# A change to a kernel

A Trainium2 kernel in Tile. Each change is traced through the code before it is run; then its result is given, and at the end why.

## The inputs

The reference program's inputs, by name, type and shape:

~~~text
x: float32 [4, 64, 128, 128]
L0_conv_in_proj_w: float32 [256, 64]
L0_conv_conv_w: float32 [128, 4]
L0_conv_conv_b: float32 [128]
L0_conv_x_proj_w: float32 [36, 128]
L0_conv_dt_proj_w: float32 [128, 4]
L0_conv_dt_proj_b: float32 [128]
L0_conv_A_log: float32 [128, 16]
L0_conv_D: float32 [128]
L0_conv_out_proj_w: float32 [64, 128]
L0_conv_proj_w: float32 [64, 64]
L0_conv_proj_b: float32 [64]
L0_conv_ln_g: float32 [64]
L0_conv_ln_b: float32 [64]
L1_conv_w1: float32 [8, 8, 8]
L1_conv_b1: float32 [8, 8]
L1_conv_w2: float32 [8, 8, 8]
L1_conv_b2: float32 [8, 8]
L2_conv_conv1_w: float32 [64, 64, 3, 3]
L2_conv_conv1_b: float32 [64]
L2_conv_bn1_g: float32 [64]
L2_conv_bn1_b: float32 [64]
L2_conv_bn1_m: float32 [64]
L2_conv_bn1_v: float32 [64]
L2_conv_conv2_w: float32 [64, 64, 3, 3]
L2_conv_conv2_b: float32 [64]
L2_conv_bn2_g: float32 [64]
L2_conv_bn2_b: float32 [64]
L2_conv_bn2_m: float32 [64]
L2_conv_bn2_v: float32 [64]
L2_conv_eca_w: float32 [1, 1, 3]
L3_conv_conv1_w: float32 [64, 64, 3, 3]
L3_conv_conv1_b: float32 [64]
L3_conv_conv2_w: float32 [64, 64, 3, 3]
L3_conv_conv2_b: float32 [64]
L3_conv_ln1_w: float32 [64]
L3_conv_ln1_b: float32 [64]
L3_conv_ln2_w: float32 [64]
L3_conv_ln2_b: float32 [64]
L3_conv_in_proj_w: float32 [256, 64]
L3_conv_conv1d_w: float32 [128, 1, 4]
L3_conv_conv1d_b: float32 [128]
L3_conv_x_proj_w: float32 [132, 128]
L3_conv_dt_proj_w: float32 [128, 4]
L3_conv_dt_proj_b: float32 [128]
L3_conv_A_log: float32 [128, 64]
L3_conv_D_param: float32 [128]
L3_conv_out_proj_w: float32 [64, 128]
L3_conv_fc1_w: float32 [256, 64]
L3_conv_fc1_b: float32 [256]
L3_conv_dw_w: float32 [256, 1, 3, 3]
L3_conv_dw_b: float32 [256]
L3_conv_fc2_w: float32 [64, 256]
L3_conv_fc2_b: float32 [64]
~~~

## The kernel

This version passes the check below.

~~~python
import math
from contextlib import ExitStack
import numpy as np
import concourse.bass as bass
import concourse.tile as tile
from concourse import mybir
from concourse._compat import with_exitstack
F32 = mybir.dt.float32
AF = mybir.ActivationFunctionType
ALU = mybir.AluOpType
AX = mybir.AxisListType
PSUM = bass.MemoryType.PSUM
DRAM = bass.MemoryType.DRAM
P = 128
B, C, HH, WW = 4, 64, 128, 128
HW = HH * WW
TC = 1024
NH = TC // 512
DI = 128
NUM, SIZE = 4, 32
NQ, DD = 4, 32
ND = DI // DD
SET6 = "natural_log_exp_and_others"
G = 16
NS_SIGN, NS_INV, N_SQUARE = 44, 36, 12
RTOL = 10.0 * 128 * 2.0 ** -23
LAMBD = 0.01
def _const_table():
    eye = np.eye(P)
    half = np.kron(np.eye(2), np.ones((C, C)))
    j2 = half / C
    c = np.arange(P)
    shift = [half * (c[:, None] - c[None, :] + 1 == k) for k in range(3)]
    p8, p16, p32 = np.arange(8), np.arange(16), np.arange(32)
    zak = np.kron(np.exp(-2j * np.pi * np.outer(p8, p8) / 8), np.eye(16))
    perm = np.kron(np.eye(8), np.eye(16)[(-p16) % 16])
    ang = 2 * np.pi * np.outer(p16, p16) / 16
    hart = np.kron(np.eye(8), np.cos(ang) + np.sin(ang))
    back = np.einsum(
        "pm,rn->prmn",
        np.exp(-2j * np.pi * np.outer(p8, p8) / 8) / np.sqrt(8.0),
        np.exp(-1j * ang),
    ).reshape(P, P) / (16.0 * np.sqrt(8.0))
    back = np.concatenate([back, back], axis=1)
    k32 = 2 * np.pi * np.outer(p32, p32) / 32
    cos, sin = np.tile(np.cos(k32), (4, 1)), np.tile(np.sin(k32), (4, 1))
    n, y = c[:, None] // SIZE, c[None, :] // SIZE
    dist = (SIZE * ((y - n) % NUM) + c[None, :] % SIZE - P / 2.0) ** 2
    side = np.arange(64, P + 1)[None, :]
    parts = {
        "eye": eye,
        "cent": eye - j2,
        "j2": j2,
        "sh0": shift[0],
        "sh1": shift[1],
        "sh2": shift[2],
        "zre": zak.real,
        "zim": zak.imag,
        "perm": perm,
        "hart": hart,
        "bre": back.real,
        "bim": -back.imag,
        "cos": cos,
        "nsin": -sin,
        "sin": sin,
        "cps": cos + sin,
        "smc": sin - cos,
        "cms": cos - sin,
        "dist": dist,
        "kcol": ((c - P / 2.0) ** 2)[:, None],
        "iarea": np.repeat(1.0 / (side * side), P, axis=0),
        "ones": np.ones((P, P)),
        "sel": np.tile(np.eye(DD), (NQ, 1)),
        "neye": -eye,
    }
    off, at = {}, 0
    for k, v in parts.items():
        off[k] = (at, at + v.shape[1])
        at += v.shape[1]
    return np.concatenate(list(parts.values()), axis=1).astype(np.float32), off
_CONST, _OFF = _const_table()
def _halves(ap, t0):
    return [ap[:, t0 + 512 * h : t0 + 512 * (h + 1)] for h in range(NH)]
class _Consts:
    def __init__(self, nc, pool, cst):
        w = _CONST.shape[1]
        self.t = pool.tile([P, w], F32, name="cst")
        nc.sync.dma_start(self.t, cst)
    def __getattr__(self, k):
        a, b = _OFF[k]
        return self.t[:, a:b]
def _dup(nc, pool, ap, name, eng=None):
    t = pool.tile([P, ap.shape[1]], F32, name=name)
    for h in range(2):
        (eng or nc.sync).dma_start(t[64 * h : 64 * (h + 1)], ap)
    return t
def _rstd(nc, out, in_, eps):
    nc.scalar.activation(out, in_, AF.Ln, bias=eps)
    nc.scalar.activation(out, out, AF.Exp, scale=-0.5)
class _Mamba:
    def __init__(self, ctx, tc, K, nst, w):
        nc = self.nc = tc.nc
        self.K, self.nst, self.ng = K, nst, nst // NQ
        cp = self.cp = ctx.enter_context(tc.tile_pool(name="mc", bufs=1))
        self.wp = ctx.enter_context(tc.tile_pool(name="mw", bufs=2))
        self.dram = ctx.enter_context(tc.tile_pool(name="md", bufs=2, space=DRAM))
        self.bp = ctx.enter_context(tc.tile_pool(name="mb", bufs=1, space=PSUM))
        self.misc = ctx.enter_context(tc.tile_pool(name="mm", bufs=2, space=PSUM))
        wx = _dup(nc, cp, w["in_wT"][:, :DI], "wx")
        self.taps = []
        for k in range(2):
            cw = cp.tile([P, DI], F32, name=f"cw{k}")
            for h in range(2):
                nc.sync.dma_start(
                    cw[64 * h : 64 * (h + 1)],
                    w["conv_wT"][2 * k + h : 2 * k + h + 1, :].to_broadcast([64, DI]),
                )
            tap = cp.tile([P, DI], F32, name=f"tap{k}")
            nc.vector.tensor_mul(tap, wx, cw)
            self.taps.append(tap)
        self.wz = cp.tile([P, DI], F32, name="wz")
        nc.vector.memset(self.wz, 0.0)
        nc.sync.dma_start(self.wz[64:], w["in_wT"][:, DI:])
        wbc = cp.tile([P, 2 * nst], F32, name="wbc")
        nc.sync.dma_start(wbc, w["xp_bcT"])
        self.spread = cp.tile([P, 2 * self.ng, NQ, DD], F32, name="spread")
        nc.vector.tensor_copy(
            self.spread.rearrange("p g q e -> p (g q) e"), wbc.unsqueeze(2).to_broadcast([P, 2 * nst, DD])
        )
        xpd = cp.tile([4, DI], F32, name="xpd")
        nc.sync.dma_start(xpd, w["xp_dt"])
        dtw = cp.tile([4, DI], F32, name="dtw")
        nc.sync.dma_start(dtw, w["dt_wT"])
        pm = self.pm()
        nc.tensor.matmul(pm[:, :DI], xpd, dtw, start=True, stop=True)
        self.wdt = cp.tile([P, DI], F32, name="wdt")
        nc.vector.tensor_copy(self.wdt, pm[:, :DI])
        cols = {}
        for k in ("conv_b", "dt_b", "D"):
            cols[k] = cp.tile([P, 1], F32, name=f"col_{k}")
            nc.sync.dma_start(cols[k], w[k])
        self.conv_b, self.dt_b = cols["conv_b"], cols["dt_b"]
        self.dD = cp.tile([P, P], F32, name="dD")
        nc.vector.tensor_scalar(self.dD, K.eye, cols["D"], None, ALU.mult)
        self.A = cp.tile([P, ND, self.ng], F32, name="A")
        with nc.allow_non_contiguous_dma(reason="the states on the partitions"):
            for q in range(NQ):
                for j in range(ND):
                    nc.sync.dma_start(
                        self.A[DD * q : DD * (q + 1), j, :],
                        w["A_log"][DD * j : DD * (j + 1), :].rearrange("e (g q) -> e g q", q=NQ)[:, :, q],
                    )
        nc.scalar.activation(self.A, self.A, AF.Exp)
        nc.vector.tensor_scalar_mul(self.A, self.A, -1.0)
        self.state = cp.tile([P, ND, self.ng], F32, name="state")
    def pm(self):
        return self.misc.tile([P, 512], F32, name="pm", tag="pm")
    def mm(self, pairs):
        pm = self.pm()
        for i, (l, r) in enumerate(pairs):
            self.nc.tensor.matmul(pm, l, r, start=i == 0, stop=i == len(pairs) - 1)
        return pm
    def t(self, name, bufs=None, w=TC):
        return self.wp.tile([P, w], F32, name=name, tag=name, bufs=bufs)
    def prepare(self, c, S, before_silu=None):
        nc, K = self.nc, self.K
        cols = [slice(512 * h, 512 * (h + 1)) for h in range(NH)]
        xc, sz = c["xc"], c["sz"] = self.t("xc"), self.t("sz")
        for h in range(NH):
            a = 512 * h
            pm = self.mm([(self.taps[0], S[:, a : a + 512]), (self.taps[1], S[:, a + 2 : a + 514])])
            nc.scalar.activation(xc[:, cols[h]], pm, AF.Identity, bias=self.conv_b)
            yield
        for h in range(NH):
            pm = self.mm([(self.wz, S[:, 512 * h + 2 : 512 * h + 514])])
            nc.scalar.copy(sz[:, cols[h]], pm)
            yield
        if before_silu:
            before_silu()
        nc.scalar.activation(xc, xc, AF.Silu)
        nc.scalar.activation(sz, sz, AF.Silu)
        nc.scalar.preload_act_table_set(SET6)
        yield
        pos, e, l, u = (self.t(k, 1) for k in ("pos", "e", "l", "u"))
        for h in range(NH):
            pm = self.mm([(self.wdt, xc[:, cols[h]])])
            nc.scalar.activation(e[:, cols[h]], pm, AF.Abs, bias=self.dt_b)
            nc.scalar.activation(pos[:, cols[h]], pm, AF.Relu, bias=self.dt_b)
            yield
        nc.scalar.activation(e, e, AF.Exp, scale=-1.0)
        nc.scalar.activation(l, e, AF.Ln, bias=1.0)
        nc.gpsimd.tensor_scalar(u, e, 1.0, 1.0, ALU.add, ALU.subtract)
        yield
        for h in range(NH):
            k = cols[h]
            pm = self.mm([(K.eye, e[:, k]), (K.neye, u[:, k]), (K.eye, l[:, k]), (K.eye, pos[:, k])])
            nc.scalar.copy(l[:, k], pm)
            yield
        d2 = self.dram.tile([2, DI, TC], F32, name="d2", tag="d2")
        nc.sync.dma_start(d2[0], l)
        nc.gpsimd.tensor_mul(u, l, xc)
        nc.sync.dma_start(d2[1], u)
        yield
        c["dl"], c["du"] = [], []
        for j in range(ND):
            for i, (k, bufs) in enumerate((("dl", 6), ("du", 6))):
                t = self.t(k, bufs)
                nc.sync.dma_start(
                    t, d2[i, DD * j : DD * (j + 1), :].unsqueeze(0).to_broadcast([NQ, DD, TC])
                )
                c[k].append(t)
        yield
    def _spread(self, k, xc, out):
        for h in range(NH):
            self.nc.tensor.matmul(
                out(h),
                self.spread[:, k].rearrange("p q e -> p (q e)"),
                xc[:, 512 * h : 512 * (h + 1)],
                start=True,
                stop=True,
            )
    def _C(self, c, g):
        cb = self.t("cb", 2)
        for h in range(NH):
            pm = self.mm([(self.spread[:, self.ng + g].rearrange("p q e -> p (q e)"), c["xc"][:, 512 * h : 512 * (h + 1)])])
            self.nc.scalar.copy(cb[:, 512 * h : 512 * (h + 1)], pm)
        return cb
    def _B(self, c, g):
        b = self.bp.tile([P, TC], F32, name="bb", tag="bb")
        self._spread(g, c["xc"], lambda h: b[:, 512 * h : 512 * (h + 1)])
        return b
    def _sums(self, c, g, hcs):
        nc, K = self.nc, self.K
        cols = [slice(512 * h, 512 * (h + 1)) for h in range(NH)]
        if g == 0:
            c["y"] = self.bp.tile([P, TC], F32, name="y", tag="y")
        for k in cols:
            if g == 0:
                for j in range(ND):
                    e = slice(DD * j, DD * (j + 1))
                    nc.tensor.matmul(c["y"][e, k], self.dD[:, e], c["xc"][:, k], start=True, stop=False)
            for j, hc in enumerate(hcs):
                nc.tensor.matmul(
                    c["y"][DD * j : DD * (j + 1), k], K.sel, hc[:, k], start=False, stop=g == self.ng - 1
                )
    def run(self, chunks, ahead, behind):
        nc = self.nc
        for c in chunks[:1]:
            for _ in ahead(c):
                pass
        owed = None
        for i, c in enumerate(chunks):
            if c.get("reset"):
                nc.gpsimd.memset(self.state, 0.0)
            def pieces():
                if i:
                    yield from behind(chunks[i - 1])
                if i + 1 < len(chunks):
                    yield from ahead(chunks[i + 1])
            side = pieces()
            b, cb = self._B(c, 0), self._C(c, 0)
            n = 0
            for g in range(self.ng):
                hcs = []
                nxt = None
                for j in range(ND):
                    da = self.t("da", 3)
                    nc.scalar.activation(da, c["dl"][j], AF.Exp, scale=self.A[:, j, g : g + 1])
                    bx = self.bp.tile([P, TC], F32, name="bx", tag="bx")
                    nc.vector.tensor_mul(bx, c["du"][j], b)
                    if j == ND - 1 and g + 1 < self.ng:
                        b = self._B(c, g + 1)
                    hs = self.t("hs", 7)
                    st = self.state[:, j, g : g + 1]
                    nc.vector.tensor_tensor_scan(hs, da, bx, st, ALU.mult, ALU.add)
                    nc.gpsimd.tensor_copy(st, hs[:, TC - 1 : TC])
                    nc.gpsimd.tensor_mul(hs, hs, cb)
                    hcs.append(hs)
                    if j == 0 and owed:
                        self._sums(*owed)
                    if j == 1 and g + 1 < self.ng:
                        nxt = self._C(c, g + 1)
                    n += 1
                    if n > 1:
                        for _ in range(self.per):
                            next(side, None)
                owed = c, g, hcs
                cb = nxt
            for _ in side:
                pass
        self._sums(*owed)
        for _ in behind(chunks[-1]):
            pass
    def gated(self, c):
        yg = self.t("yg", 1)
        self.nc.vector.tensor_mul(yg, c["y"], c["sz"])
        return yg
    def project(self, wT, y, plus=None):
        pm = self.pm()
        for h in range(NH):
            rows = slice(64 * h, 64 * (h + 1))
            if plus is not None:
                self.nc.tensor.matmul(pm[rows], self.K.eye[:, rows], plus, start=True, stop=False)
            self.nc.tensor.matmul(
                pm[rows], wT, y[:, 512 * h : 512 * (h + 1)], start=plus is None, stop=True
            )
        return pm
    def rstd(self, sq, eps):
        pv = self.mm([(self.K.j2, sq)])
        _rstd(self.nc, sq, pv, eps)
@with_exitstack
def layer0(ctx, tc, K, w, x, x1):
    nc = tc.nc
    m = _Mamba(ctx, tc, K, 16, w)
    m.per = 2
    cp, wp = m.cp, m.wp
    eps = cp.tile([P, 1], F32, name="eps")
    nc.vector.memset(eps, 1e-5)
    pw = cp.tile([64, 64], F32, name="pw")
    nc.sync.dma_start(pw, w["proj_w"])
    ow = cp.tile([64, DI], F32, name="ow")
    nc.sync.dma_start(ow, w["out_w"])
    pb = cp.tile([64, 1], F32, name="pb")
    nc.sync.dma_start(pb, w["proj_b"])
    pm = m.pm()
    nc.tensor.matmul(pm[:64, :64], pw, K.cent[:64, :64], start=True, stop=True)
    m1 = cp.tile([64, 64], F32, name="m1")
    nc.vector.tensor_copy(m1, pm[:64, :64])
    pm = m.pm()
    nc.tensor.matmul(pm[:, :64], ow, m1, start=True, stop=True)
    woT = cp.tile([P, 64], F32, name="woT")
    nc.vector.tensor_copy(woT, pm[:, :64])
    cent2 = cp.tile([64, P], F32, name="cent2")
    for h in range(2):
        nc.vector.tensor_copy(cent2[:, 64 * h : 64 * (h + 1)], K.cent[:64, :64])
    pm = m.pm()
    nc.tensor.matmul(pm[:, :1], cent2, pb, start=True, stop=True)
    ob = cp.tile([P, 1], F32, name="ob")
    nc.vector.tensor_copy(ob, pm[:, :1])
    lng = _dup(nc, cp, w["ln_g"], "lng")
    lnb = _dup(nc, cp, w["ln_b"], "lnb")
    finish = []
    def flush():
        while finish:
            finish.pop()()
    def ahead(c):
        b, t0 = c["at"]
        S = m.t("S", 2, TC + 2)
        for h, back in ((0, 3), (1, 2)):
            rows = S[64 * h : 64 * (h + 1)]
            lead = min(back, max(0, back - t0))
            if lead:
                if b:
                    nc.sync.dma_start(rows[:, :lead], x[b - 1, :, HW - lead :])
                else:
                    nc.gpsimd.memset(rows[:, :lead], 0.0)
            nc.sync.dma_start(rows[:, lead:], x[b, :, t0 - back + lead : t0 - back + TC + 2])
        c["res"] = m.t("res", 2, 512)
        for h, src in enumerate(_halves(x[b], t0)):
            nc.sync.dma_start(c["res"][64 * h : 64 * (h + 1)], src)
        yield from m.prepare(c, S, flush)
    def behind(c):
        yg = m.gated(c)
        yield
        pm = m.project(woT, yg)
        pc = m.t("pc", 2, 512)
        nc.scalar.activation(pc, pm, AF.Identity, bias=ob)
        o = m.t("o", 2, 512)
        nc.scalar.activation(o, pm, AF.Square, bias=ob)
        yield
        m.rstd(o, eps)
        yield
        nc.gpsimd.tensor_mul(o, pc, o)
        yield
        def last():
            nc.scalar.activation(o, o, AF.Silu, scale=lng, bias=lnb)
            nc.gpsimd.tensor_add(o, o, c["res"])
            b, t0 = c["at"]
            for h, dst in enumerate(_halves(x1[b], t0)):
                nc.sync.dma_start(dst, o[64 * h : 64 * (h + 1)])
        finish.append(last)
    chunks = [{"at": divmod(i * TC, HW), "reset": i == 0} for i in range(B * HW // TC)]
    m.run(chunks, ahead, behind)
    flush()
def _gradients(ctx, tc, K, x1, out):
    nc = tc.nc
    R = 32
    with tc.tile_pool(name="sob", bufs=2) as sp, tc.tile_pool(name="sobc", bufs=1) as sc, tc.tile_pool(
        name="sobp", bufs=1, space=PSUM
    ) as pp:
        best = sc.tile([P, B, HH // R], F32, name="best")
        for b in range(B):
            img = x1[b].rearrange("c (h r w) -> (c h) r w", h=2, w=C)
            for k in range(HH // R):
                r0 = k * R
                X = sp.tile([P, R + 2, C + 2], F32, name="X", tag="X")
                lo, hi = max(r0 - 1, 0), min(r0 + R + 1, HH)
                at = lo - (r0 - 1)
                nc.gpsimd.memset(X[:, :, 0:1], 0.0)
                nc.gpsimd.memset(X[:, :, C + 1 : C + 2], 0.0)
                if at:
                    nc.gpsimd.memset(X[:, 0:1, :], 0.0)
                if hi < r0 + R + 1:
                    nc.gpsimd.memset(X[:, R + 1 : R + 2, :], 0.0)
                nc.sync.dma_start(X[:, at : at + hi - lo, 1 : C + 1], img[:, lo:hi, :])
                up, mid, dn = X[:, 0:R, :], X[:, 1 : R + 1, :], X[:, 2 : R + 2, :]
                v = sp.tile([P, R, C + 2], F32, name="v", tag="v")
                nc.gpsimd.tensor_add(v, up, dn)
                nc.vector.scalar_tensor_tensor(v, mid, 2.0, v, ALU.mult, ALU.add)
                d = sp.tile([P, R, C + 2], F32, name="d", tag="d")
                nc.gpsimd.tensor_sub(d, dn, up)
                gx = sp.tile([P, R, C], F32, name="gx", tag="gx")
                nc.vector.tensor_sub(gx, v[:, :, 2:], v[:, :, :C])
                gy = sp.tile([P, R, C], F32, name="gy", tag="gy")
                nc.vector.tensor_add(gy, d[:, :, 2:], d[:, :, :C])
                nc.vector.scalar_tensor_tensor(gy, d[:, :, 1 : C + 1], 2.0, gy, ALU.mult, ALU.add)
                nc.scalar.activation(gx, gx, AF.Abs)
                nc.scalar.activation(gy, gy, AF.Abs)
                nc.gpsimd.tensor_add(gx, gx, gy)
                nc.vector.tensor_reduce(best[:, b, k : k + 1], gx, AX.XY, ALU.max)
        top = sc.tile([P, B], F32, name="top")
        nc.vector.tensor_reduce(top, best, AX.X, ALU.max)
        pt = pp.tile([B, P], F32, name="pt")
        nc.tensor.transpose(pt, top, K.eye)
        bmax = sc.tile([B, 1], F32, name="bmax")
        nc.vector.tensor_reduce(bmax, pt, AX.X, ALU.max)
        po = pp.tile([P, 1], F32, name="po")
        nc.tensor.matmul(po, K.ones[:B, :], bmax, start=True, stop=True)
        nc.vector.tensor_scalar_mul(out, po, 1.0 / B)
def _dual_window(tc, K, lm, nscale, r4):
    nc = tc.nc
    with ExitStack() as ctx:
        cp = ctx.enter_context(tc.tile_pool(name="dw", bufs=1))
        ip = ctx.enter_context(tc.tile_pool(name="dwi", bufs=2))
        pp = ctx.enter_context(tc.tile_pool(name="dwp", bufs=2, space=PSUM))
        ps1 = ctx.enter_context(tc.tile_pool(name="dws", bufs=2, space=PSUM))
        def col(name, n=1):
            return cp.tile([P, n], F32, name=name)
        def small(n):
            return ps1.tile([P, 8], F32, name="sm", tag="sm")[:, :n]
        win = col("win")
        nc.scalar.activation(win, K.kcol, AF.Exp, scale=nscale)
        pz = small(2)
        nc.tensor.matmul(pz[:, 0:1], K.zre, win, start=True, stop=True)
        nc.tensor.matmul(pz[:, 1:2], K.zim, win, start=True, stop=True)
        z = col("z", 2)
        nc.vector.tensor_copy(z, pz)
        z2 = col("z2", 2)
        nc.vector.tensor_mul(z2, z, z)
        d = col("d")
        nc.vector.tensor_add(d, z2[:, 0:1], z2[:, 1:2])
        nc.vector.tensor_scalar_max(d, d, 1e-30)
        nc.scalar.activation(d, d, AF.Sqrt)
        rd = col("rd")
        nc.vector.reciprocal(rd, d)
        ph = col("ph", 2)
        nc.vector.tensor_scalar(ph, z, rd, None, ALU.mult)
        nc.vector.tensor_scalar_mul(ph[:, 1:2], ph[:, 1:2], -1.0)
        pr = small(2)
        nc.tensor.matmul(pr, K.perm, ph, start=True, stop=True)
        ev, od = col("ev", 2), col("od", 2)
        nc.vector.tensor_add(ev, ph, pr)
        nc.vector.tensor_sub(od, ph, pr)
        c = col("c", 2)
        nc.vector.tensor_sub(c[:, 0:1], ev[:, 0:1], od[:, 1:2])
        nc.vector.tensor_add(c[:, 1:2], ev[:, 1:2], od[:, 0:1])
        nc.vector.tensor_scalar_mul(c, c, 0.5)
        km = cp.tile([P, P], F32, name="km")
        nc.vector.tensor_scalar(km, K.hart, d, None, ALU.mult)
        pk = pp.tile([P, 2, P], F32, name="pk", tag="pk")
        nc.tensor.transpose(pk[:, 0, :], km, K.eye)
        nc.vector.tensor_scalar(km, pk[:, 0, :], d, None, ALU.mult)
        k2 = cp.tile([P, P], F32, name="k2")
        pw = km
        for i in range(N_SQUARE):
            scr = ip.tile([P, P], F32, name="scr", tag="scr")
            s = ip.tile([P, 1], F32, name="s", tag="s")
            nc.scalar.activation(scr, pw, AF.Square, accum_out=s)
            pk = pp.tile([P, 2, P], F32, name="pk", tag="pk")
            nc.tensor.matmul(pk[:, 0, :], pw, pw, start=True, stop=True)
            pt = small(1)
            nc.tensor.matmul(pt, K.ones, s, start=True, stop=True)
            rs = ip.tile([P, 1], F32, name="rs", tag="rs")
            nc.vector.reciprocal(rs, pt)
            if i == 0:
                nc.vector.tensor_copy(k2, pk[:, 0, :])
            pw = ip.tile([P, P], F32, name="pw", tag="pw")
            nc.vector.tensor_scalar(pw, pk[:, 0, :], rs, None, ALU.mult)
        tr = col("tr", 2)
        for i, o in enumerate((k2, K.eye)):
            scr = ip.tile([P, P], F32, name="scr", tag="scr")
            nc.vector.tensor_mul(scr, pw, o)
            nc.vector.tensor_reduce(tr[:, i : i + 1], scr, AX.X, ALU.add)
        pt = small(2)
        nc.tensor.matmul(pt, K.ones, tr, start=True, stop=True)
        rn = col("rn")
        rt = col("rt")
        nc.vector.reciprocal(rt, pt[:, 1:2])
        nc.vector.tensor_mul(rn, rt, pt[:, 0:1])
        nc.scalar.activation(rn, rn, AF.Sqrt)
        nc.vector.tensor_scalar_mul(rn, rn, 1.001)
        nc.vector.reciprocal(rn, rn)
        nc.vector.tensor_scalar(km, km, rn, None, ALU.mult)
        tau = RTOL / 1.001
        i75 = cp.tile([P, 2, P], F32, name="i75")
        X = ip.tile([P, 2, P], F32, name="X", tag="X")
        for i, sg in enumerate((tau, -tau)):
            nc.vector.tensor_scalar_mul(i75[:, i, :], K.eye, 0.75)
            nc.vector.scalar_tensor_tensor(X[:, i, :], K.eye, sg, km, ALU.mult, ALU.add)
        for _ in range(NS_SIGN):
            py = pp.tile([P, 2, P], F32, name="pk", tag="pk")
            for i in range(2):
                nc.tensor.matmul(py[:, i, :], X[:, i, :], X[:, i, :], start=True, stop=True)
            Z = ip.tile([P, 2, P], F32, name="Z", tag="Z")
            nc.vector.scalar_tensor_tensor(Z, py, -0.25, i75, ALU.mult, ALU.add)
            px = pp.tile([P, 2, P], F32, name="pk", tag="pk")
            for i in range(2):
                nc.tensor.matmul(px[:, i, :], X[:, i, :], Z[:, i, :], start=True, stop=False)
                nc.tensor.matmul(px[:, i, :], Z[:, i, :], X[:, i, :], start=False, stop=True)
            X = ip.tile([P, 2, P], F32, name="X", tag="X")
            nc.vector.tensor_copy(X, px)
        pi, qi = cp.tile([P, P], F32, name="pi"), cp.tile([P, P], F32, name="qi")
        nc.vector.tensor_sub(qi, X[:, 0, :], X[:, 1, :])
        nc.vector.tensor_scalar_mul(qi, qi, 0.5)
        nc.vector.tensor_sub(pi, K.eye, qi)
        pk = pp.tile([P, 2, P], F32, name="pk", tag="pk")
        nc.tensor.matmul(pk[:, 0, :], km, pi, start=True, stop=False)
        nc.tensor.matmul(pk[:, 0, :], pi, km, start=False, stop=True)
        A = cp.tile([P, P], F32, name="A")
        nc.vector.scalar_tensor_tensor(A, pk[:, 0, :], 0.5, qi, ALU.mult, ALU.add)
        X = A
        for _ in range(NS_INV):
            py = pp.tile([P, 2, P], F32, name="pk", tag="pk")
            nc.tensor.matmul(py[:, 0, :], A, X, start=True, stop=True)
            Z = ip.tile([P, P], F32, name="Zi", tag="Zi")
            nc.vector.scalar_tensor_tensor(Z, py[:, 0, :], -0.5, K.eye, ALU.mult, ALU.add)
            px = pp.tile([P, 2, P], F32, name="pk", tag="pk")
            nc.tensor.matmul(px[:, 0, :], X, Z, start=True, stop=False)
            nc.tensor.matmul(px[:, 0, :], Z, X, start=False, stop=True)
            X = ip.tile([P, P], F32, name="Xi", tag="Xi")
            nc.vector.tensor_copy(X, px[:, 0, :])
        pu = small(2)
        nc.tensor.matmul(pu, pi, c, start=True, stop=True)
        nc.vector.tensor_copy(c, pu)
        pu = small(2)
        nc.tensor.matmul(pu, X, c, start=True, stop=True)
        fac = col("fac")
        nc.vector.tensor_scalar(fac, lm, -0.125, 0.5 * math.log(5.0) - 0.25 * math.log(2.0), ALU.mult, ALU.add)
        nc.scalar.activation(fac, fac, AF.Exp)
        nc.vector.tensor_mul(fac, fac, rn)
        nc.vector.tensor_mul(fac, fac, d)
        v = col("v", 2)
        nc.vector.tensor_scalar(v, pu, fac, None, ALU.mult)
        pr4 = small(NUM)
        for m in range(NUM):
            a = P - SIZE * m
            nc.tensor.matmul(pr4[:, m : m + 1], K.bre[:, a : a + P], v[:, 0:1], start=True, stop=False)
            nc.tensor.matmul(pr4[:, m : m + 1], K.bim[:, a : a + P], v[:, 1:2], start=False, stop=True)
        nc.vector.tensor_copy(r4, pr4)
@with_exitstack
def layer1(ctx, tc, K, w, x1, x2):
    nc = tc.nc
    cp = ctx.enter_context(tc.tile_pool(name="l1c", bufs=1))
    mg = cp.tile([P, 1], F32, name="mg")
    _gradients(ctx, tc, K, x1, mg)
    lm = cp.tile([P, 1], F32, name="lm")
    nc.scalar.activation(lm, mg, AF.Ln, scale=20.0 / (HH * WW))
    nscale = cp.tile([P, 1], F32, name="nscale")
    nc.scalar.activation(nscale, lm, AF.Exp, scale=0.5)
    nc.vector.tensor_scalar_mul(nscale, nscale, -math.pi / 25.0)
    amp = cp.tile([P, 1], F32, name="amp")
    nc.vector.tensor_scalar(amp, lm, 0.125, 0.25 * math.log(2.0) - 0.5 * math.log(5.0), ALU.mult, ALU.add)
    nc.scalar.activation(amp, amp, AF.Exp)
    r4 = cp.tile([P, NUM], F32, name="r4")
    _dual_window(tc, K, lm, nscale, r4)
    def outer(name, col_, tab):
        t = cp.tile([P, NUM, SIZE], F32, name=name)
        nc.vector.tensor_mul(
            t, tab.unsqueeze(1).to_broadcast([P, NUM, SIZE]), col_.unsqueeze(2).to_broadcast([P, NUM, SIZE])
        )
        return t
    fa = cp.tile([P, 2, NUM, SIZE], F32, name="fa")
    fb = cp.tile([P, 2, NUM, SIZE], F32, name="fb")
    rb = r4.unsqueeze(2).to_broadcast([P, NUM, SIZE])
    for t, i, tab in ((fa, 0, K.cos), (fa, 1, K.nsin), (fb, 0, K.cps), (fb, 1, K.smc)):
        nc.vector.tensor_mul(t[:, i], tab.unsqueeze(1).to_broadcast([P, NUM, SIZE]), rb)
    hm = cp.tile([P, NUM, SIZE], F32, name="hm")
    hmf = hm.rearrange("p y l -> p (y l)")
    nc.scalar.activation(hmf, K.dist, AF.Exp, scale=nscale)
    nc.vector.tensor_scalar(hmf, hmf, amp, None, ALU.mult)
    ga = cp.tile([P, 2, NUM, SIZE], F32, name="ga")
    lt = cp.tile([P, 2, SIZE, NUM, SIZE], F32, name="lt")
    for i, tab, rtab in ((0, K.cps, K.cos), (1, K.cms, K.sin)):
        nc.vector.tensor_mul(ga[:, i], hm, tab.unsqueeze(1).to_broadcast([P, NUM, SIZE]))
        for xx in range(NUM):
            nc.vector.tensor_mul(
                lt[:, i, :, xx, :],
                hm[:, xx, :].unsqueeze(2).to_broadcast([P, SIZE, SIZE]),
                rtab.unsqueeze(1).to_broadcast([P, SIZE, SIZE]),
            )
    NG = C // G
    w1 = cp.tile([P, NG, P], F32, name="w1")
    nc.sync.dma_start(w1, w["w1bd"].rearrange("g p q -> p g q"))
    w2 = cp.tile([P, NG, P], F32, name="w2")
    nc.sync.dma_start(w2, w["w2bd"].rearrange("g p q -> p g q"))
    b1 = cp.tile([P, NG], F32, name="b1")
    nc.sync.dma_start(b1, w["b1p"])
    b2 = cp.tile([P, NG, P], F32, name="b2")
    nc.sync.dma_start(b2.rearrange("p g q -> p (g q)"), w["b2r"].to_broadcast([P, NG * P]))
    xp = ctx.enter_context(tc.tile_pool(name="l1x", bufs=2))
    wp = ctx.enter_context(tc.tile_pool(name="l1w", bufs=1))
    pa = ctx.enter_context(tc.tile_pool(name="l1p", bufs=4, space=PSUM))
    MU = P // G
    for b in range(B):
        X = xp.tile([P, HH, C], F32, name="X1", tag="X1")
        nc.sync.dma_start(X, x1[b].rearrange("c (h r w) -> (c h) r w", h=2, w=C))
        for g in range(NG):
            ch = slice(g * G, (g + 1) * G)
            def ps():
                return pa.tile([P, 1024], F32, name="p1", tag="p1")
            Z = wp.tile([P, 2, P, G], F32, name="Z", tag="Z", bufs=2)
            for c0 in range(0, G, 4):
                p = ps().rearrange("p (c i m) -> p c i m", c=4, i=2)
                for c in range(4):
                    nc.tensor.matmul(
                        p[:, c], X[:, :, g * G + c0 + c], fa.rearrange("p i m k -> p (i m k)"), start=True, stop=True
                    )
                nc.vector.tensor_copy(Z[:, :, :, c0 : c0 + 4].rearrange("p i m c -> p c i m"), p)
            O = wp.tile([P, G, P], F32, name="O", tag="O")
            for k0 in range(0, G, 8):
                p = ps().rearrange("p (k n) -> p k n", k=8)
                for k in range(8):
                    rows = slice((k0 + k) * MU, (k0 + k + 1) * MU)
                    for i in range(2):
                        nc.tensor.matmul(
                            p[:, k],
                            Z[:, i, rows, :].rearrange("p m c -> p (m c)"),
                            fb[:, i].rearrange("p m k -> p (m k)"),
                            start=i == 0,
                            stop=i == 1,
                        )
                nc.scalar.copy(O[:, k0 : k0 + 8], p)
            O1 = wp.tile([P, G, P], F32, name="O1", tag="O1")
            for k0 in range(0, G, 8):
                p = ps().rearrange("p (k n) -> p k n", k=8)
                for k in range(0, 8, 4):
                    nc.tensor.matmul(p[:, k : k + 4], w1[:, g], O[:, k0 + k : k0 + k + 4], start=True, stop=True)
                nc.scalar.activation(O1[:, k0 : k0 + 8], p, AF.Relu, bias=b1[:, g : g + 1])
            xs = wp.tile([P, G, P], F32, name="xs", tag="xs")
            for k0 in range(0, G, 8):
                ks = slice(k0, k0 + 8)
                p = ps().rearrange("p (k n) -> p k n", k=8)
                for k in range(8):
                    nc.tensor.matmul(p[:, k], O1[:, k0 + k], w2[:, g], start=True, stop=True)
                nc.vector.tensor_add(xs[:, ks], p, b2[:, g].unsqueeze(1).to_broadcast([P, 8, P]))
                cl = wp.tile([P, 8, P], F32, name="cl", tag="cl")
                nc.vector.tensor_scalar(cl, xs[:, ks], -LAMBD, LAMBD, ALU.max, ALU.min)
                nc.gpsimd.tensor_sub(xs[:, ks], xs[:, ks], cl)
            V = wp.tile([P, 2, G, P], F32, name="V", tag="V", bufs=2)
            xr = xs.rearrange("p k (m c) -> p (k m) c", c=G)
            for c0 in range(0, G, 4):
                p = ps().rearrange("p (c i m) -> p c i m", c=4, i=2)
                for c in range(4):
                    nc.tensor.matmul(
                        p[:, c], xr[:, :, c0 + c], ga.rearrange("p i m k -> p (i m k)"), start=True, stop=True
                    )
                nc.scalar.copy(V[:, :, c0 : c0 + 4, :].rearrange("p i c m -> p c i m"), p)
            Vl = V.rearrange("p i c (y l) -> p i l y c", l=SIZE)
            Xl = X[:, :, ch].rearrange("p (y l) c -> p l y c", l=SIZE)
            for l0 in range(0, SIZE, 16):
                p = ps().rearrange("p (l y c) -> p l y c", l=16, y=NUM)
                for l in range(16):
                    for i in range(2):
                        nc.tensor.matmul(
                            p[:, l],
                            lt[:, i, l0 + l].rearrange("p x k -> p (x k)"),
                            Vl[:, i, l0 + l],
                            start=i == 0,
                            stop=i == 1,
                        )
                nc.vector.tensor_add(Xl[:, l0 : l0 + 16], Xl[:, l0 : l0 + 16], p)
        nc.sync.dma_start(x2[b].rearrange("c (h r w) -> (c h) r w", h=2, w=C), X)
def _blockdiag(w):
    o = np.zeros((C // G, P // G, G, P // G, G), w.dtype)
    for g in range(C // G):
        for m in range(P // G):
            for j in range(G // 8):
                o[g, m, 8 * j : 8 * j + 8, m, 8 * j : 8 * j + 8] = w[g * (G // 8) + j]
    return o.reshape(C // G, P, P)
def _layer1_weights(w1, b1, w2, b2):
    b1, b2 = b1.reshape(C // G, 1, G), b2.reshape(C // G, 1, G)
    rep = (C // G, P // G, G)
    return {
        "w1bd": _blockdiag(w1),
        "w2bd": _blockdiag(w2),
        "b1p": np.broadcast_to(b1, rep).reshape(C // G, P).T,
        "b2r": np.broadcast_to(b2, rep).reshape(1, -1),
    }
RW = WW + 2
def _conv(tc, pool, W, src, done):
    nc = tc.nc
    for r in range(0, HH, 4):
        p = pool.tile([P, 4, WW], F32, name="cv", tag="cv")
        for k in range(9):
            dy, dx = divmod(k, 3)
            nc.tensor.matmul(
                p, W[:, k, :], src[:, r + dy : r + dy + 4, dx : dx + WW], start=k == 0, stop=k == 8
            )
        done(r, p)
@with_exitstack
def layer2_convs3(ctx, tc, K, w, w3, x2, x3, t3):
    nc = tc.nc
    cp = ctx.enter_context(tc.tile_pool(name="l2c", bufs=1))
    wp = ctx.enter_context(tc.tile_pool(name="l2w", bufs=3))
    cv = ctx.enter_context(tc.tile_pool(name="l2p", bufs=6, space=PSUM))
    sm = ctx.enter_context(tc.tile_pool(name="l2s", bufs=1, space=PSUM))
    wts = []
    for src in (w["c1"], w["c2"], w3["c1"], w3["c2"]):
        t = cp.tile([P, 9, P], F32, name=f"cw{len(wts)}")
        nc.gpsimd.memset(t, 0.0)
        for h in range(2):
            nc.sync.dma_start(t[64 * h : 64 * (h + 1), :, 64 * h : 64 * (h + 1)], src)
        wts.append(t)
    eps = cp.tile([P, 1], F32, name="eps2")
    nc.vector.memset(eps, 1e-5)
    norms = []
    for i in "12":
        g, b, m, v, cb = (
            _dup(nc, cp, w[k], f"{k}_") for k in (f"bn{i}_g", f"bn{i}_b", f"bn{i}_m", f"bn{i}_v", f"c{i}_b")
        )
        _rstd(nc, v, v, eps)
        nc.vector.tensor_mul(g, g, v)
        nc.vector.tensor_sub(cb, cb, m)
        nc.vector.tensor_mul(cb, cb, g)
        nc.vector.tensor_add(cb, cb, b)
        norms.append((g, cb))
    bias3 = [_dup(nc, cp, w3[k], f"{k}3") for k in ("c1_b", "c2_b")]
    eca = cp.tile([P, 3], F32, name="eca")
    nc.sync.dma_start(eca, w["eca"].to_broadcast([P, 3]))
    band = cp.tile([P, P], F32, name="band")
    nc.vector.tensor_scalar(band, K.sh0, eca[:, 0:1], None, ALU.mult)
    nc.vector.scalar_tensor_tensor(band, K.sh1, eca[:, 1:2], band, ALU.mult, ALU.add)
    nc.vector.scalar_tensor_tensor(band, K.sh2, eca[:, 2:3], band, ALU.mult, ALU.add)
    bufs = []
    for i in range(2):
        t = cp.tile([P, HH + 2, RW], F32, name=f"img{i}")
        nc.gpsimd.memset(t[:, 0:1, :], 0.0)
        nc.gpsimd.memset(t[:, HH + 1 : HH + 2, :], 0.0)
        nc.gpsimd.memset(t[:, :, 0:1], 0.0)
        nc.gpsimd.memset(t[:, :, RW - 1 : RW], 0.0)
        bufs.append(t)
    a, bb = bufs
    ain, bin_ = (t[:, 1 : HH + 1, 1 : WW + 1] for t in bufs)
    def into(dst, func, scale, bias):
        def done(r, p):
            nc.scalar.activation(dst[:, r : r + 4, :], p, func, scale=scale, bias=bias)
        return done
    NSUM = HH // 2 + 1
    for pr in range(2):
        img2 = x2[2 * pr : 2 * pr + 2].rearrange("b c (r w) -> (b c) r w", w=WW)
        img3 = x3[2 * pr : 2 * pr + 2].rearrange("b c (r w) -> (b c) r w", w=WW)
        for r in range(0, HH, 32):
            nc.sync.dma_start(ain[:, r : r + 32, :], img2[:, r : r + 32, :])
        _conv(tc, cv, wts[0], a, into(bin_, AF.Relu, *norms[0]))
        _conv(tc, cv, wts[1], bb, into(ain, AF.Relu, *norms[1]))
        part = wp.tile([P, 2, NSUM], F32, name="part", tag="part")
        nc.vector.memset(part[:, 1, 0:1], 0.0)
        nc.vector.tensor_reduce(part[:, 0, 0:1], ain[:, HH // 2 :, WW // 2 :], AX.XY, ALU.add)
        for i in range(1, NSUM):
            j = HH // 2 - i
            nc.vector.tensor_reduce(part[:, 0, i : i + 1], ain[:, j, j:], AX.X, ALU.add)
            nc.vector.tensor_reduce(part[:, 1, i : i + 1], ain[:, j + 1 :, j], AX.X, ALU.add)
        add = wp.tile([P, NSUM], F32, name="add", tag="add")
        nc.vector.tensor_add(add, part[:, 0, :], part[:, 1, :])
        sq = wp.tile([P, NSUM], F32, name="sq", tag="sq")
        nc.vector.tensor_tensor_scan(sq, K.ones[:, :NSUM], add, 0.0, ALU.mult, ALU.add)
        nc.vector.tensor_mul(sq, sq, K.iarea)
        py = sm.tile([P, NSUM], F32, name="py", tag="py")
        nc.tensor.matmul(py, band, sq, start=True, stop=True)
        sg = wp.tile([P, NSUM], F32, name="sg", tag="sg")
        nc.scalar.activation(sg, py, AF.Sigmoid)
        nc.vector.tensor_mul(sg, sg, sq)
        gate = wp.tile([P, 1], F32, name="gate", tag="gate")
        nc.vector.tensor_reduce(gate, sg, AX.X, ALU.add)
        nc.vector.tensor_scalar_mul(gate, gate, 1.0 / NSUM)
        for r in range(0, HH, 8):
            rows = slice(r, r + 8)
            res = wp.tile([P, 8, WW], F32, name="res2", tag="res2")
            nc.sync.dma_start(res, img2[:, rows, :])
            nc.vector.scalar_tensor_tensor(res, ain[:, rows, :], gate, res, ALU.mult, ALU.add)
            nc.scalar.activation(ain[:, rows, :], res, AF.Relu)
            nc.sync.dma_start(img3[:, rows, :], ain[:, rows, :])
        _conv(tc, cv, wts[2], a, into(bin_, AF.Relu, 1.0, bias3[0]))
        tok = t3[2 * pr : 2 * pr + 2].rearrange("b c (r w) -> (b c) r w", w=WW)
        stage = {}
        def store(r, p):
            if r % 16 == 0:
                stage["t"] = wp.tile([P, 16, WW], F32, name="tok", tag="tok", bufs=2)
            nc.vector.tensor_scalar(stage["t"][:, r % 16 : r % 16 + 4, :], p, bias3[1], None, ALU.add)
            if r % 16 == 12:
                nc.sync.dma_start(tok[:, r - 12 : r + 4, :], stage["t"])
        _conv(tc, cv, wts[3], bb, store)
@with_exitstack
def layer3_mamba(ctx, tc, K, w, t3, x3, s3, n3):
    nc = tc.nc
    m = _Mamba(ctx, tc, K, 64, w)
    m.per = 1
    cp = m.cp
    eps = cp.tile([P, 1], F32, name="eps3")
    nc.vector.memset(eps, 1e-5)
    woT = cp.tile([P, 64], F32, name="woT")
    nc.sync.dma_start(woT, w["out_wT"])
    g1, b1, g2, b2 = (_dup(nc, cp, w[k], f"{k}_") for k in ("ln1_w", "ln1_b", "ln2_w", "ln2_b"))
    def centred(x, out):
        pm = m.mm([(K.cent, x)])
        nc.scalar.copy(out[0], pm)
        nc.scalar.activation(out[1], pm, AF.Square)
    last = {}
    def ahead(c):
        b, t0 = c["at"]
        X = m.t("X", 2)
        if t0:
            nc.sync.dma_start(X[:64], t3[b, :, t0 - 1 : t0 - 1 + TC])
        else:
            nc.gpsimd.memset(X[:64, 0:1], 0.0)
            nc.sync.dma_start(X[:64, 1:], t3[b, :, : TC - 1])
        nc.sync.dma_start(X[64:], t3[b, :, t0 : t0 + TC])
        c["tr"], c["xr"] = m.t("tr", 2, 512), m.t("xr", 2, 512)
        for h in range(NH):
            nc.sync.dma_start(c["tr"][64 * h : 64 * (h + 1)], _halves(t3[b], t0)[h])
            nc.sync.dma_start(c["xr"][64 * h : 64 * (h + 1)], _halves(x3[b], t0)[h])
        yield
        S = m.t("S", 2, TC + 2)
        if t0:
            nc.gpsimd.tensor_copy(S[:, :2], last["S"][:, TC : TC + 2])
        else:
            nc.gpsimd.memset(S[:, :2], 0.0)
        for h in range(NH):
            xs, sq = m.t("nxc", 2, 512), m.t("nsq", 2, 512)
            centred(X[:, 512 * h : 512 * (h + 1)], (xs, sq))
            yield
            m.rstd(sq, eps)
            yield
            cols = S[:, 2 + 512 * h : 514 + 512 * h]
            nc.gpsimd.tensor_mul(cols, xs, sq)
            nc.gpsimd.tensor_scalar(cols, cols, g1, b1, ALU.mult, ALU.add)
            yield
        if not t0:
            nc.gpsimd.memset(S[:64, 2:3], 0.0)
        last["S"] = S
        yield from m.prepare(c, S)
    def behind(c):
        yg = m.gated(c)
        yield
        tr = c["tr"]
        pm = m.project(woT, yg, tr)
        nc.scalar.copy(tr, pm)
        yield
        nc.gpsimd.tensor_add(c["xr"], c["xr"], tr)
        xs, o = m.t("nxc", 2, 512), m.t("o", 2, 512)
        centred(tr, (xs, o))
        yield
        m.rstd(o, eps)
        yield
        nc.gpsimd.tensor_mul(o, xs, o)
        nc.gpsimd.tensor_scalar(o, o, g2, b2, ALU.mult, ALU.add)
        b, t0 = c["at"]
        for h in range(NH):
            nc.sync.dma_start(_halves(s3[b], t0)[h], c["xr"][64 * h : 64 * (h + 1)])
            nc.sync.dma_start(_halves(n3[b], t0)[h], o[64 * h : 64 * (h + 1)])
        yield
    chunks = [{"at": (b, t0), "reset": t0 == 0} for b in range(B) for t0 in range(0, HW, TC)]
    m.run(chunks, ahead, behind)
@with_exitstack
def layer3_ffn(ctx, tc, K, w, n3, s3, out):
    nc = tc.nc
    R = 16
    HR = (R + 2) // 2
    cp = ctx.enter_context(tc.tile_pool(name="ffc", bufs=1))
    wp = ctx.enter_context(tc.tile_pool(name="ffw", bufs=2))
    hp = ctx.enter_context(tc.tile_pool(name="ffp", bufs=2, space=PSUM))
    dp = ctx.enter_context(tc.tile_pool(name="ffd", bufs=4, space=PSUM))
    op = ctx.enter_context(tc.tile_pool(name="ffo", bufs=2, space=PSUM))
    f1 = cp.tile([P, 2, 2, P], F32, name="f1")
    nc.vector.memset(f1, 0.0)
    for h in range(2):
        nc.sync.dma_start(f1[64 * h : 64 * (h + 1), h], w["fc1_wT"].rearrange("c (t q) -> c t q", t=2))
    f2 = cp.tile([P, 2, 64], F32, name="f2")
    nc.sync.dma_start(f2, w["fc2_wT"].rearrange("(t q) c -> q t c", t=2))
    cols = {}
    for k in ("fc1_b", "dw_b"):
        cols[k] = cp.tile([P, 2], F32, name=f"ff_{k}")
        nc.sync.dma_start(cols[k], w[k].rearrange("(t q) o -> q (t o)", t=2))
    dww = cp.tile([P, 2, 9], F32, name="dww")
    nc.sync.dma_start(dww, w["dw_w"].rearrange("(t q) k -> q t k", t=2))
    diag = cp.tile([P, 2, 9, P], F32, name="diag")
    for t in range(2):
        for k in range(9):
            nc.vector.tensor_scalar(diag[:, t, k, :], K.eye, dww[:, t, k : k + 1], None, ALU.mult)
    b2 = _dup(nc, cp, w["fc2_b"], "fc2b_")
    for b in range(B):
        nimg = n3[b].rearrange("c (r w) -> c r w", w=WW)
        simg = s3[b].rearrange("c (r w) -> c r w", w=WW)
        oimg = out[b].rearrange("c (r w) -> c r w", w=WW)
        for r0 in range(0, HH, R):
            N = wp.tile([P, HR, WW], F32, name="N", tag="N")
            rng = []
            if r0 == 0:
                nc.vector.memset(N[:64, 0:1, :], 0.0)
            if r0 + R == HH:
                nc.vector.memset(N[64:, HR - 1 : HR, :], 0.0)
            for h in range(2):
                lo, hi = r0 - 1 + h * HR, r0 - 1 + (h + 1) * HR
                a, e = max(lo, 0), min(hi, HH)
                rng.append((a - lo, e - lo))
                nc.sync.dma_start(N[64 * h : 64 * (h + 1), a - lo : e - lo, :], nimg[:, a:e, :])
            res = wp.tile([P, R // 2, WW], F32, name="res3", tag="res3")
            for q in range(R // 4):
                h, k = q % 2, q // 2
                nc.sync.dma_start(
                    res[64 * h : 64 * (h + 1), 4 * k : 4 * k + 4, :], simg[:, r0 + 4 * q : r0 + 4 * q + 4, :]
                )
            g = []
            for t in range(2):
                himg = wp.tile([P, R + 2, RW], F32, name=f"h{t}", tag=f"h{t}")
                nc.gpsimd.memset(himg[:, :, 0:1], 0.0)
                nc.gpsimd.memset(himg[:, :, RW - 1 : RW], 0.0)
                if r0 == 0:
                    nc.gpsimd.memset(himg[:, 0:1, :], 0.0)
                if r0 + R == HH:
                    nc.gpsimd.memset(himg[:, R + 1 : R + 2, :], 0.0)
                for h in range(2):
                    a, e = rng[h]
                    while a < e:
                        n = min(3, e - a)
                        ph = hp.tile([P, 3, WW], F32, name="ph", tag="ph")
                        nc.tensor.matmul(ph[:, :n, :], f1[:, h, t, :], N[:, a : a + n, :], start=True, stop=True)
                        nc.vector.tensor_scalar(
                            himg[:, h * HR + a : h * HR + a + n, 1 : WW + 1],
                            ph[:, :n, :],
                            cols["fc1_b"][:, t : t + 1],
                            None,
                            ALU.add,
                        )
                        a += n
                gt = wp.tile([P, R, WW], F32, name=f"g{t}", tag=f"g{t}")
                for r in range(0, R, 4):
                    pd = dp.tile([P, 4, WW], F32, name="pd", tag="pd")
                    for k in range(9):
                        dy, dx = divmod(k, 3)
                        nc.tensor.matmul(
                            pd,
                            diag[:, t, k, :],
                            himg[:, r + dy : r + dy + 4, dx : dx + WW],
                            start=k == 0,
                            stop=k == 8,
                        )
                    nc.scalar.activation(gt[:, r : r + 4, :], pd, AF.Gelu, bias=cols["dw_b"][:, t : t + 1])
                g.append(gt)
            o = wp.tile([P, R // 2, WW], F32, name="o3", tag="o3")
            for k in range(R // 8):
                po = op.tile([P, 4, WW], F32, name="po", tag="po")
                for h in range(2):
                    r = 4 * (2 * k + h)
                    for t in range(2):
                        nc.tensor.matmul(
                            po[64 * h : 64 * (h + 1)], f2[:, t, :], g[t][:, r : r + 4, :], start=t == 0, stop=t == 1
                        )
                rows = slice(4 * k, 4 * k + 4)
                nc.vector.scalar_tensor_tensor(o[:, rows, :], po, b2, res[:, rows, :], ALU.add, ALU.add)
            for q in range(R // 4):
                h, k = q % 2, q // 2
                nc.sync.dma_start(
                    oimg[:, r0 + 4 * q : r0 + 4 * q + 4, :], o[64 * h : 64 * (h + 1), 4 * k : 4 * k + 4, :]
                )
def _col(v):
    return v.reshape(-1, 1)
def _mamba_weights(i, pre, conv_w, conv_b, dt_b, d):
    r = i[pre + "dt_proj_w"].shape[1]
    xp = i[pre + "x_proj_w"]
    return {
        "in_wT": i[pre + "in_proj_w"].T,
        "conv_wT": conv_w.reshape(DI, 4).T,
        "conv_b": _col(conv_b),
        "xp_dt": xp[:r],
        "xp_bcT": xp[r:].T,
        "dt_wT": i[pre + "dt_proj_w"].T,
        "dt_b": _col(dt_b),
        "D": _col(d),
        "A_log": i[pre + "A_log"],
    }
def _weights(i):
    a, c, d = "L0_conv_", "L2_conv_", "L3_conv_"
    w0 = _mamba_weights(i, a, i[a + "conv_w"], i[a + "conv_b"], i[a + "dt_proj_b"], i[a + "D"])
    w0 |= {
        "proj_w": i[a + "proj_w"],
        "out_w": i[a + "out_proj_w"],
        "proj_b": _col(i[a + "proj_b"]),
        "ln_g": _col(i[a + "ln_g"]),
        "ln_b": _col(i[a + "ln_b"]),
    }
    w1 = _layer1_weights(*(i["L1_conv_" + k] for k in ("w1", "b1", "w2", "b2")))
    def conv(v):
        return v.transpose(1, 2, 3, 0).reshape(C, 9, C)
    w2 = {"c1": conv(i[c + "conv1_w"]), "c2": conv(i[c + "conv2_w"]), "eca": i[c + "eca_w"].reshape(1, 3)}
    for k in "12":
        w2[f"c{k}_b"] = _col(i[f"{c}conv{k}_b"])
        for s in "gbmv":
            w2[f"bn{k}_{s}"] = _col(i[f"{c}bn{k}_{s}"])
    w3 = _mamba_weights(i, d, i[d + "conv1d_w"], i[d + "conv1d_b"], i[d + "dt_proj_b"], i[d + "D_param"])
    w3 |= {
        "c1": conv(i[d + "conv1_w"]),
        "c2": conv(i[d + "conv2_w"]),
        "out_wT": i[d + "out_proj_w"].T,
        "fc1_wT": i[d + "fc1_w"].T,
        "fc2_wT": i[d + "fc2_w"].T,
        "dw_w": i[d + "dw_w"].reshape(-1, 9),
    }
    for k in ("ln1_w", "ln1_b", "ln2_w", "ln2_b", "fc1_b", "dw_b", "fc2_b"):
        w3[k] = _col(i[d + k])
    w3["c1_b"], w3["c2_b"] = _col(i[d + "conv1_b"]), _col(i[d + "conv2_b"])
    return {"l0": w0, "l1": w1, "l2": w2, "l3": w3}
@with_exitstack
def kernel_body(ctx, tc, w, cst, x, out):
    nc = tc.nc
    kp = ctx.enter_context(tc.tile_pool(name="const", bufs=1))
    K = _Consts(nc, kp, cst)
    dp = ctx.enter_context(tc.tile_pool(name="dram", bufs=1, space=DRAM))
    x1, x2, x3, t3, s3, n3 = (
        dp.tile([B, C, HW], F32, name=f"d_{n}") for n in ("x1", "x2", "x3", "t3", "s3", "n3")
    )
    layer0(tc, K, w["l0"], x, x1)
    layer1(tc, K, w["l1"], x1, x2)
    layer2_convs3(tc, K, w["l2"], w["l3"], x2, x3, t3)
    layer3_mamba(tc, K, w["l3"], t3, x3, s3, n3)
    layer3_ffn(tc, K, w["l3"], n3, s3, out)
def kernel(**inputs):
    import concourse.bacc as bacc
    from concourse.bass_utils import run_bass_kernel_spmd
    i = {k: np.asarray(v) for k, v in inputs.items()}
    nc = bacc.Bacc("TRN2", target_bir_lowering=False, num_devices=1)
    arrays = {}
    def given(name, a):
        arrays[name] = np.ascontiguousarray(a)
        return nc.dram_tensor(name, a.shape, F32, kind="ExternalInput").ap()
    x = given("in_x", i["x"].reshape(B, C, HW))
    cst = given("in_const", _CONST)
    w = {
        layer: {k: given(f"in_{layer}_{k}", a) for k, a in group.items()}
        for layer, group in _weights(i).items()
    }
    out = nc.dram_tensor("out_0", (B, C, HW), F32, kind="ExternalOutput").ap()
    with tile.TileContext(nc) as tc:
        kernel_body(tc, w, cst, x, out)
    r = run_bass_kernel_spmd(nc, [arrays], core_ids=[0])
    return r.results[0]["out_0"].reshape(B, C, HH, WW)
~~~

## The check

Each version is built for the chip and then run in the instruction-level simulator with its race detector on. The run must end, and the outputs must be finite and agree with the reference within bounds. A version can fail by a data race, a semaphore race, a deadlock, NaN or inf, wrong values, a read of memory that it has not written, or a refusal by the build. The simulator fills memory that was never written with NaN and refuses most reads of bytes that still belong to an earlier tile. Tile gives a tile its slot at its first write; tiles of one tag take their slots in the order in which the code first writes them, while other ready work may be reordered; a deadlock over slots is found when the kernel is built.

## Change 1, to the kernel above

~~~diff
--- before.py
+++ after.py
@@ -100,6 +100,7 @@
 class _Mamba:
     def __init__(self, ctx, tc, K, nst, w):
         nc = self.nc = tc.nc
+        self.tc = tc
         self.K, self.nst, self.ng = K, nst, nst // NQ
         cp = self.cp = ctx.enter_context(tc.tile_pool(name="mc", bufs=1))
         self.wp = ctx.enter_context(tc.tile_pool(name="mw", bufs=2))
@@ -173,13 +174,18 @@
             yield
         for h in range(NH):
             pm = self.mm([(self.wz, S[:, 512 * h + 2 : 512 * h + 514])])
-            nc.scalar.copy(sz[:, cols[h]], pm)
-            yield
-        if before_silu:
-            before_silu()
-        nc.scalar.activation(xc, xc, AF.Silu)
-        nc.scalar.activation(sz, sz, AF.Silu)
-        nc.scalar.preload_act_table_set(SET6)
+            at = nc.scalar.copy(sz[:, cols[h]], pm)
+            if h < NH - 1:
+                yield
+        tc = self.tc
+        with tc.high_priority():
+            if before_silu:
+                at = before_silu(at) or at
+            for t in (xc, sz):
+                with tc.issue_after(at.ins):
+                    at = nc.scalar.activation(t, t, AF.Silu)
+            with tc.issue_after(at.ins):
+                nc.scalar.preload_act_table_set(SET6)
         yield
         pos, e, l, u = (self.t(k, 1) for k in ("pos", "e", "l", "u"))
         for h in range(NH):
@@ -340,9 +346,8 @@
     lng = _dup(nc, cp, w["ln_g"], "lng")
     lnb = _dup(nc, cp, w["ln_b"], "lnb")
     finish = []
-    def flush():
-        while finish:
-            finish.pop()()
+    def flush(at=None):
+        return finish.pop()(at) if finish else None
     def ahead(c):
         b, t0 = c["at"]
         S = m.t("S", 2, TC + 2)
@@ -372,12 +377,14 @@
         yield
         nc.gpsimd.tensor_mul(o, pc, o)
         yield
-        def last():
-            nc.scalar.activation(o, o, AF.Silu, scale=lng, bias=lnb)
+        def last(at):
+            with tc.issue_after(at.ins) if at else ExitStack():
+                at = nc.scalar.activation(o, o, AF.Silu, scale=lng, bias=lnb)
             nc.gpsimd.tensor_add(o, o, c["res"])
             b, t0 = c["at"]
             for h, dst in enumerate(_halves(x1[b], t0)):
                 nc.sync.dma_start(dst, o[64 * h : 64 * (h + 1)])
+            return at
         finish.append(last)
     chunks = [{"at": divmod(i * TC, HW), "reset": i == 0} for i in range(B * HW // TC)]
     m.run(chunks, ahead, behind)
~~~

### Trace

1. The hunks, in order.
   - Hunk 1 stores `self.tc = tc` in `_Mamba`. No buffer is touched.
   - Hunk 2, in `prepare`: the handle of the `sz` copy is kept in `at`, and the yield after the last `sz` half is dropped. The Silu block runs under `tc.high_priority()`, with `issue_after` edges chaining copy, `before_silu`, Silu of `xc`, Silu of `sz` and the table preload. Tags touched are `xc` and `sz`; no tile is new.
   - Hunk 3: `flush` changes from `while finish: finish.pop()()` to `return finish.pop()(at) if finish else None`. It touches the Python list `finish`.
   - Hunk 4: `last` takes `at`, issues its Silu after it, and returns the Silu's handle. It touches tags `o` and `res`, and DRAM `x1`.

2. Hunk 1. Is `tc` in scope? `__init__(self, ctx, tc, K, nst, w)` has it, and `prepare` reads `tc = self.tc` before using it. Nothing else in `prepare` is called `tc`. This closes.

3. Hunk 2, the handles. Is `at` always bound before `at.ins`? The loop `for h in range(NH)` has NH = 2 trips, so `at` is the copy of h = 1. `before_silu(at) or at` keeps that copy where `flush` returns None. In layer 3 `m.prepare(c, S)` gives `before_silu=None`, so `at` is the copy there too. The loop `for t in (xc, sz)` shadows no method, since `self.t` is an attribute.

4. Hunk 2, the edges. Could they form a cycle? For layer 0 the ScalarE chain is: copy of `sz` half 1, Silu of `o` (older chunk), Silu of `xc`, Silu of `sz`, preload. Each edge runs from an instruction traced earlier to one traced later on the same engine. The data edges also run forward: `xc` is written by the two Identity activations, `sz` by the two copies, and `o` by `nc.gpsimd.tensor_mul(o, pc, o)` in `behind`, traced before `ahead` of that trip. No edge runs backward, so there is no cycle among them.

5. Could the raised priority make a slot cycle? The block first-writes no SBUF or PSUM tile: `xc`, `sz` and `o` were written before it, and `res` is only read. The block leaves the first-write order within each tag unchanged. The internals of `tc.high_priority()` are not printed, so nothing is claimed of them beyond priority. The Silu of `o` is in place with operands `lng` and `lnb`, [128,1] SBUF columns, which the Trainium skill on ScalarE allows as per-partition pointers for scale and bias.

6. The dropped yield. Does the side generator lose work? In `run`, `for _ in range(self.per): next(side, None)` advances pieces, and `for _ in side: pass` drains the rest before the next chunk. One step fewer only places the later pieces earlier. `c["dl"]` and `c["du"]` are still filled before chunk i + 1 starts. Nothing is lost by this.

7. Hunk 4, syntax and types. `with tc.issue_after(at.ins) if at else ExitStack():` parses as one conditional expression. `ExitStack` is imported. `at` is a parameter rebound inside, so it is local. `return at` yields the Silu's handle, used as `at.ins`. For the closing `flush()` `at` is None, so the empty `ExitStack` is entered. `last` binds `o` and `c` from its own call of `behind`, so each closure holds its own chunk.

8. Hunk 3. Does `finish` ever hold more than one entry when `flush` is called? The appends come from `finish.append(last)`, at the end of `behind`. The pops come from `before_silu` in `prepare`, and from the final `flush()`.
   The chunk count is B * HW // TC = 4 * 16384 / 1024 = 64.
   - Before the loop: `ahead(chunks[0])` calls `flush` with an empty list.
   - i = 0: no `behind`; `ahead(1)` flushes an empty list.
   - i = 1: `behind(0)` appends last0, then `ahead(2)` pops last0. The list is empty.
   - i = 30: `behind(29)` appends last29, `ahead(31)` pops it. Empty.
   - i = 62: `behind(61)` appends last61, `ahead(63)` pops it. Empty.
   - i = 63: `behind(62)` appends last62. The test `if i + 1 < len(chunks)` is 64 < 64, false, so there is no `ahead` and no pop.
   - After the loop: `for _ in behind(chunks[-1])` appends last63. The list is [last62, last63].
   - Then `flush()`: `finish.pop()` takes last63 and runs it. There is no loop any more, so last62 stays in the list and is never traced.

9. What did last62 write? Its `nc.sync.dma_start(dst, o[64 * h : 64 * (h + 1)])` is the only store into `x1` for chunk 62. `divmod(62 * 1024, 16384)` is (3, 14336), and `_halves(x1[3], 14336)` covers columns 14336 to 15359 over all 64 channels. Chunk 61 covers 13312 to 14335 and chunk 63 covers 15360 to 16383. No other line writes `x1`: `layer1` only reads it and stores to `x2`. So 64 x 1024 floats of the DRAM tile `d_x1` are never written.

10. Who reads them first? `_gradients` has `img = x1[b].rearrange("c (h r w) -> (c h) r w", h=2, w=C)`, with 128 rows of 64 per half image. For b = 3 and h = 1, columns 14336 to 15359 are offsets 6144 to 7167 of that half, rows 96 to 111. At k = 3, r0 = 96, lo = 95 and hi = 128, so `nc.sync.dma_start(X[:, at : at + hi - lo, 1 : C + 1], img[:, lo:hi, :])` reads all of them. The k = 2 trip (lo = 63, hi = 97) already reads row 96. That is a DRAM read of bytes nothing wrote, on every schedule.

11. What follows if the run goes on? The simulator's fill is NaN there, so `v`, `d`, `gx` and `gy` take NaN. The origin is the unwritten read in the DMA; non-finite values are its consequence.

12. Weighing. The edges, the priority and the dropped yield close. The one fault is certain: the final `flush()` drains one entry of two, chunk 62 is never stored to `x1`, and `_gradients` loads that hole. The read of never-written DRAM is met first and NaN comes after it, so the forecast is a failure by an unwritten read, with NaN as the close alternative for how it is reported.

Verdict before the run: it reads memory that it has not written, or goes out of bounds (chance of passing: 3 in 100).

### Result

The version produced NaN or inf.

~~~text
NonfiniteError: d_x1_62 has 4096 nan elements, 1.4705882352941175%
~~~

## Trying a fix

Steps 8 to 10 found this fault. The k = 2 load for b = 3 takes 34 rows, 128 x 34 x 64 = 278528 elements of `d_x1`; only row 96 of half 1 is unwritten, 64 x 64 = 4096, the 1.47% reported. The closing call must drain both entries.

~~~diff
--- before.py
+++ after.py
@@ -389,5 +389,6 @@
     chunks = [{"at": divmod(i * TC, HW), "reset": i == 0} for i in range(B * HW // TC)]
     m.run(chunks, ahead, behind)
-    flush()
+    while finish:
+        flush()
 def _gradients(ctx, tc, K, x1, out):
     nc = tc.nc
~~~

The closing loop pops last63 and then last62, the order of the kernel before the change, so chunk 62 reaches `x1`. Both `o` tiles and both `res` tiles fit their two slots, and no tile is first written there. The in-loop `flush` still meets at most one entry, so the chained edges stay. What remains is a fault in layers 1 to 3 that the early stop hid; the build already accepted their order. Chance of passing: 94 in 100.

The patched version passed the check.

The run confirms that storing chunk 62 clears the NaN, and that no second fault in the later layers was hidden from this check; the patched version was not run on a chip. The patch cures the fault and keeps the change's in-loop chain. The two closing Silu calls get no edge between them, which matches the kernel before the change. Looping inside `flush`, passing `at` along, would mend it too.

## Why change 1 failed

The rule that decides the case comes from the code: every closure in `finish` holds the only store of its chunk, so every one must have run before `layer1` reads `x1`. Before the change `while finish:` guaranteed this, however many entries had piled up. The NaN fill comes from the stated check.

On a chip (not run), layer 1 would read whatever that DRAM held: wrong output, as the code shows.

The trace in hindsight. Right cause, but step 12 misjudged the report. Step 8 decided it with its count of appends and pops, and steps 9 and 10 located the hole, down to row 96 in the k = 2 trip.

False in step 12: "The read of never-written DRAM is met first and NaN comes after it". The run reported the read itself as NaN elements in `d_x1_62`; no separate refusal came first. The close alternative named there was the actual report.

The doubt about `tc.high_priority()` and the edges is settled for the check only: the patched version keeps both, builds and passes.

To carry over. When a loop that drains a list of deferred closures becomes a single pop, count entries at the last call: in a software pipeline the final trip can append without a matching pop, and a store is then lost.
